# A change to a kernel

A Trainium2 kernel in raw Bass. Each change is traced through the code before it is run; then its result is given, and at the end why.

## The inputs

From the reference program:

~~~python
kernel_name = 'mk_audio_tower_d1_tok_audfeat1024_r4_b6c59b'
~~~

The reference program's inputs, by name, type and shape:

~~~text
x: float32 [8, 750, 256]
L0_attn_bind_key: float32 [256]
L0_attn_unbind_key: float32 [256]
L0_attn_gate: float32 [1]
L0_attn_decay: float32 []
L0_ffn_integration_weight: float32 [256]
L0_ffn_mu: float32 [256]
L0_ffn_router_w1: float32 [256, 64]
L0_ffn_router_b1: float32 [64]
L0_ffn_router_w2: float32 [64, 8]
L0_ffn_router_b2: float32 [8]
L0_ffn_halt_w1: float32 [256, 64]
L0_ffn_halt_b1: float32 [64]
L0_ffn_halt_w2: float32 [64, 1]
L0_ffn_halt_b2: float32 [1]
L0_ffn_expert_w1: float32 [8, 512, 64]
L0_ffn_expert_b1: float32 [8, 64]
L0_ffn_expert_w2: float32 [8, 64, 768]
L0_ffn_expert_b2: float32 [8, 768]
L0_ffn_shared_w1: float32 [512, 64]
L0_ffn_shared_b1: float32 [64]
L0_ffn_shared_w2: float32 [64, 768]
L0_ffn_shared_b2: float32 [768]
L0_ffn_shared_weight: float32 []
L0_ffn_refine_w1: float32 [256, 512]
L0_ffn_refine_b1: float32 [512]
L0_ffn_refine_w2: float32 [512, 256]
L0_ffn_refine_b2: float32 [256]
~~~

## The kernel

This version passes the check below. Parts that the changes do not touch are left out, as marked.

~~~python
import concourse.bass as bass
from concourse import mybir
from contextlib import ExitStack
P = 128
BATCH, SEQ, D = 8, 750, 256
SEG, DIL = 256, 2
NS = -(-SEQ // SEG)
NT = BATCH * NS
TAIL = (SEQ - (NS - 1) * SEG + DIL - 1) // DIL
E, HID, REF = 8, 64, 512
KD = D // P
EC = E * HID // P
PC = EC - 1
ORDER = [1, 2, 3, 4, 5, 6, 0, 7]
REP, NREP = 36, 4
MR = (NREP - 1) * REP + E
BR = 3
NX = 2 * NS
LN_EPS = 1e-5
_KEPT = [[("ident", P), ("part", 6), ("decay", 1), ("gate", 1), ("sw", 1), ("b1r", 1),
          ("w2r", E), ("b2r", E), ("mu", D), ("iw", D), ("rb2", D), ("w2h", 1), ("b1e", EC), ("b1s", 1),
          ("rb1", REF // P), ("hb2", 1), ("w1r", KD * HID)],
         [("w1s", 2 * KD * P), ("w1e", 2 * KD * E * HID)],
         [("r1", KD * REF)]]
_STAGED = [[("bind", KD * D), ("unbind", KD * D)],
           [("expand", EC * P), ("w2a", 3 * 3 * D), ("w2b", 3 * 3 * D)],
           [("r2", REF // P * D), ("w2e", PC * 3 * D)]]
_ALL = sum(_KEPT + _STAGED, [])
def _columns(groups):
    return sum(n for group in groups for _, n in group)
def _offsets():
    at, out = 0, {}
    for name, n in _ALL:
        out[name] = (at, n)
        at += n
    return out
OFF = _offsets()
NKEPT, NSTAGED = _columns(_KEPT), _columns(_STAGED)
TAN, RB = BR * BR * D, BR * D
NWORK = NS * (TAN + RB) + 3 * BR * D + 2 * D
class Tile:
    def __init__(self, b, s, low=None):
        self.b, self.s = b, s
        self.n = b * NS + s
        self.low = self.n if low is None else low
        self.x, self.turn = self.n % NX, self.n // NX
    def at(self, k):
        q, s = divmod(self.s + k, NS)
        return Tile(self.b + q, s, self.low + k)
    def exists(self):
        return not isinstance(self.n, int) or 0 <= self.n < NT
def passed(eng, sem, tile, back=0, per=1, step=None):
    step = per if step is None else step
    if tile.low - back < 0:
        assert isinstance(tile.n, int)
        return
    eng.wait_ge(sem, (tile.n - back) * per + step)
PARTS = [slice(0, 2), slice(2, EC)]
ENDS = [slice(0, HID), slice(HID, P)]
def audio_layer(nc, x, params, out):
    fp32, f32r, bf16 = mybir.dt.float32, mybir.dt.float32r, mybir.dt.bfloat16
    u32 = mybir.dt.uint32
    ALU, ACT, AX = mybir.AluOpType, mybir.ActivationFunctionType, mybir.AxisListType
    ctx = ExitStack()
    with ctx:
        def sb(name, shape, dt=fp32):
            return ctx.enter_context(nc.sbuf_tensor(name, shape, dt))
        def ps(name, cols):
            return ctx.enter_context(nc.psum_tensor(name, [P, cols], fp32))
        def sem(name):
            return ctx.enter_context(nc.semaphore(name))
        par = sb("par", [P, NKEPT])
        work = sb("work", [P, NWORK])
        def pv(name, rows=P):
            a, n = OFF[name]
            return par[0:rows, a:a + n]
        def staged(name, rows=P):
            a, n = OFF[name]
            return work[0:rows, a - NKEPT:a - NKEPT + n]
        ident = pv("ident")
# ... lines 81 to 83 left out
        w1s = pv("w1s").rearrange("p (k c m) -> p k c m", k=2 * KD, c=1)
# ... lines 85 to 88 left out
        SK = HID + 2
# ... lines 90 to 112 left out
        acc = work[:, w0:w0 + 2 * D].rearrange("p (a d) -> p a d", a=2)
# ... lines 114 to 136 left out
        xf = [sb(f"xf{s}", [P, D]) for s in range(NS)]
        u0 = [sb(f"u0{s}", [P, D]) for s in range(NS)]
        base = [sb(f"base{s}", [P, D]) for s in range(NS)]
        xfT = sb("xfT", [P, KD, P])
# ... lines 141 to 161 left out
        th2 = sb("th2", [P, NS])
        nh = sb("nh", [P, 1])
        h2c = sb("h2c", [P, 1])
        vu = [sb(f"vu{s}", [P, 2, D]) for s in range(NS)]
        x1 = [sb(f"x1{s}", [P, D]) for s in range(NS)]
        x1T = sb("x1T", [P, 2 * KD, P])
        t1 = sb("t1", [P, D])
        both = sb("both", [P, 2, D])
# ... lines 170 to 172 left out
        rgp = [sb(f"rg_{w}", [P, REF // P, P], f32r) for w in ("hi", "lo")]
        y = [sb(f"y{s}", [P, D]) for s in range(NS)]
        ctl = [ps("ctl0", 1024), ps("ctl1", 1024)]
        refined = ctl[0][:, 3 * D:4 * D]
        pa = ps("pa", 512)
        pb = ps("pb", 512)
        cd = ps("cd", 1024)
        pc, pd = cd[:, 0:512], cd[:, 512:1024]
        par_in = [sem(f"par_in{i}") for i in range(len(_KEPT))]
        stage_in = [sem(f"stage_in{i}") for i in range(len(_STAGED))]
        x_in = [sem(f"x_in{s}") for s in range(NX)]
        y_out = [sem(f"y_out{s}") for s in range(NS)]
        pad_zero, set_dve, set_act, set_pe, set_pool = (
            sem(n) for n in ("pad_zero", "set_dve", "set_act", "set_pe", "set_pool"))
        dve_link = sem("dve_link")
        (xT_ps, score_ps, eT_ps, att_ps, xnT_ps, retr_ps, xfT_ps, rh_ps, lg_ps, mT_ps, me_ps, s1_ps, e1_ps,
         halt1_ps, u1_ps, x1T_ps, s2_ps, e2_ps, halt2_ps, u2_ps, x2T_ps, rl1_ps, rl2_ps) = (
            sem(n) for n in ("xT_ps score_ps eT_ps att_ps xnT_ps retr_ps xfT_ps rh_ps lg_ps mT_ps me_ps s1_ps "
                             "e1_ps halt1_ps u1_ps x1T_ps s2_ps e2_ps halt2_ps u2_ps x2T_ps rl1_ps rl2_ps").split())
        (xT_sb, ex_sb, eT_sb, xfT_sb, rh_sb, tw_sb, mT_sb, me_sb, s1_sb, e1_sb, th1_sb, u1_sb, x1T_sb, s2_sb,
         e2_sb, th2_sb, u2_sb, x2T_sb, rg_sb, sp1_sb, sp2_sb, gh1_sb, gh2_sb,
         rgh_sb, eb1_sb, eb2_sb) = (
            sem(n) for n in ("xT_sb ex_sb eT_sb xfT_sb rh_sb tw_sb mT_sb me_sb s1_sb e1_sb th1_sb u1_sb x1T_sb "
                             "s2_sb e2_sb th2_sb u2_sb x2T_sb rg_sb sp1_sb sp2_sb gh1_sb gh2_sb rgh_sb eb1_sb eb2_sb").split())
        (smax_v, mv1_v, xn_v, scan_v, mv2_v, xf_v, dif_v, mask_v, hm1_v, x1_v, hm2_v,
         x2_v, y_v, gl1_v, gl2_v, pq1_v, sl1_v, sl2_v, en1_v, en2_v) = (
            sem(n) for n in ("smax_v mv1_v xn_v scan_v mv2_v xf_v dif_v mask_v hm1_v x1_v hm2_v "
                             "x2_v y_v gl1_v gl2_v pq1_v sl1_v sl2_v en1_v en2_v").split())
        vpe1_g, rs1_g, hx_g, vpe2_g, rs2_g, u0_g, bs_g, base_g, hl1_g, hl2_g, u1_g, rgl_g = (
            sem(n) for n in "vpe1_g rs1_g hx_g vpe2_g rs2_g u0_g bs_g base_g hl1_g hl2_g u1_g rgl_g".split())
        block = ctx.enter_context(nc.Block())
        def pairs(tile, j, c):
            return mexp[tile.s][:, :, :].rearrange("p (c j) m -> p j c m", j=2)[:, j, c, :]
        def run(slot):
            for t in range(-3, NT + 3):
                slot(Tile(t // NS, t % NS))
        @block.sync
        def _(sp):
            def load(groups, i, dst, first, done):
                a = _columns(groups[0:i])
                z = a + _columns(groups[i:i + 1])
                sp.dma_start(dst[:, a:z], params[:, first + a:first + z]).then_inc(done[i], 16)
            x_pairs = x.rearrange("(r two) d -> r (two d)", two=DIL)
            load(_STAGED, 0, work, NKEPT, stage_in)
            load(_KEPT, 0, par, 0, par_in)
            for s in range(2):
                sp.dma_start(xa[s][:, :], x_pairs[s * P:(s + 1) * P, 0:D]).then_inc(x_in[s], 16)
            load(_STAGED, 1, work, NKEPT, stage_in)
            load(_STAGED, 2, work, NKEPT, stage_in)
            load(_KEPT, 1, par, 0, par_in)
            load(_KEPT, 2, par, 0, par_in)
            sp.wait_ge(pad_zero, 1)
            def slot(t):
                z, o = t.at(4), t.at(-3)
                if z.exists() and z.low > 1:
                    rows = TAIL if z.s == NS - 1 else P
                    passed(sp, att_ps, z, back=NX)
                    src = x_pairs[bass.ds(z.b * (SEQ // DIL) + z.s * P, rows), 0:D]
                    sp.dma_start(xa[z.x][0:rows, :], src).then_inc(x_in[z.x], 16)
                if o.exists():
                    passed(sp, y_v, o)
                    sp.dma_start(out[bass.ds(o.n * P, P), :], y[o.s][:, :]).then_inc(y_out[o.s], 16)
# ... lines 235 to 238 left out
        def _(pool):
            TT = nc.gpsimd.tensor_tensor
# ... lines 241 to 247 left out
            r2m = staged("r2").rearrange("p (c m) -> p c m", c=REF // P)
            TT(r2m, r2m, pv("iw").unsqueeze(1).to_broadcast([P, REF // P, D]), ALU.mult).then_inc(set_pool, 1)
            pool.wait_ge(set_pool, 3)
            def mask_lo(tile, j, done, gl_v, read, back):
                passed(pool, gl_v, tile)
                passed(pool, me_sb, tile, per=2, step=j + 1)
                passed(pool, read, tile, back=back, per=BR, step=j + 2)
                for c in [slice(0, 2), slice(2, PC)] if j == 0 else [slice(0, PC)]:
                    TT(hm[1][:, j, c, :], gl[:, c, :], pairs(tile, j, c), ALU.mult).then_inc(done, 1)
            def slot(t):
                f, n, m, o = t.at(1), t.at(-1), t.at(-2), t.at(-3)
                if t.exists():
                    for j in range(2):
                        mask_lo(t, j, hl1_g, gl1_v, *((u2_ps, 2) if m.exists() else (u1_ps, 1)))
                if o.exists():
                    passed(pool, rgh_sb, o)
# ... lines 264 to 273 left out
                if m.exists():
                    passed(pool, x1_v, m)
                    TT(vu[m.s][:, 1, :], x1[m.s][:, :], pv("mu"), ALU.subtract).then_inc(u1_g, 1)
                if t.exists():
                    passed(pool, y_v, t, back=NS)
# ... lines 279 to 291 left out
                if f.exists():
                    passed(pool, xf_v, f)
                    passed(pool, x1_v, f, back=NS)
                    TT(u0[f.s][:, :], xf[f.s][:, :], pv("mu"), ALU.subtract).then_inc(u0_g, 1)
                    if f.low == 0:
                        pool.wait_ge(set_act, 3)
# ... lines 298 to 303 left out
        def _(pe):
# ... lines 305 to 311 left out
            pe.wait_ge(par_in[0], 16)
            def hidden(dst, rows, w, chunks, rhs, nk, done=None):
                for c in chunks:
                    for q in range(nk):
                        last = mm(dst[0:rows, c * P:(c + 1) * P], w[:, q, c, :], rhs[:, q, :],
                                  start=(q == 0), stop=(q == nk - 1))
                if done is not None:
                    last.then_inc(done, 1)
            def shared_control(dst, sab, done, ncols):
                for a in range(0, ncols, 512):
                    z = min(ncols, a + 512)
                    mm(dst[:, a:z], sab[:, 0, :], w2sa[:, a:z], start=True, stop=False)
                    last = mm(dst[:, a:z], sab[0:SK, 1, :], w2sb[:, a:z], start=False, stop=True)
                last.then_inc(done, 1)
            def spans(ncols):
                return [(a, min(ncols, a + 512)) for a in range(0, ncols, 512)]
            def expert_hi(dst, j, tile, hi_v, a, z):
                for c in range(PC):
                    if j == 0 and a == 0 and c == 2:
                        passed(pe, hi_v, tile, per=3, step=2)
                    for i in range(2):
                        mm(dst[:, a:z], hm[0][:, j, c, :], w2e[i][:, c, a:z], start=(c == 0 and i == 0), stop=False)
            def expert_end(dst, j, tile, end_v, ncols):
                passed(pe, end_v, tile, per=2, step=j + 1)
                for a, z in spans(ncols):
                    mm(dst[:, a:z], hm[0][:, j, PC, :], w2a[:, 1 + j, a:z], start=False, stop=False)
            def expert_lo(dst, j, tile, lo_g, end_sb, done, ncols):
                rows = MR if j == 0 else P
                passed(pe, lo_g, tile, per=3, step=2 * j + 1)
                for a, z in spans(ncols):
                    for c in range(PC):
                        if j == 0 and a == 0 and c == 2:
                            passed(pe, lo_g, tile, per=3, step=2)
                        mm(dst[:, a:z], hm[1][:, j, c, :], w2e[0][:, c, a:z], start=False, stop=False)
                passed(pe, end_sb, tile, per=2, step=j + 1)
                for a, z in spans(ncols):
                    last = mm(dst[:, a:z], end[tile.s][0:rows, j, :], w2b[0:rows, 1 + j, a:z], start=False, stop=True)
                last.then_inc(done, 1)
            def expert_control(dst, j, tile, hi_v, end_v, lo_g, end_sb, done, ncols):
                for a, z in spans(ncols):
                    expert_hi(dst, j, tile, hi_v, a, z)
                expert_end(dst, j, tile, end_v, ncols)
                expert_lo(dst, j, tile, lo_g, end_sb, done, ncols)
            def slot(t):
                z, f, n, m, o = t.at(3), t.at(1), t.at(-1), t.at(-2), t.at(-3)
                if t.exists():
                    passed(pe, s1_sb, t)
                    mm(pb[:, 0:1], sh1[:, :], pv("w2h"), start=True, stop=True).then_inc(halt1_ps, 1)
                    passed(pe, mT_sb, t)
                    both = maskT[:, :, :].rearrange("e j m -> e (j m)")
                    for c in range(EC):
                        last = mm(cd[:, 2 * c * P:2 * (c + 1) * P], expandb[:, c, :], both, start=True, stop=True)
                        if c % 2:
                            last.then_inc(me_ps, 1)
# ... lines 366 to 369 left out
                    if m.exists():
                        passed(pe, u2_sb, m, per=BR, step=2)
                    else:
                        passed(pe, u1_sb, t, back=1, per=BR)
                    shared_control(ctl[0], sab1, u1_ps, 2 * D)
                if o.exists():
                    hidden(ctl[1][:, 512:1024], P, r1, range(EC // 2, EC), x2T, KD, rl1_ps)
                if f.exists():
                    passed(pe, ex_sb, f)
                    if t.exists():
                        passed(pe, me_sb, t, per=2, step=1)
                    else:
                        passed(pe, xT_sb, f)
                    nc.tensor.transpose(pc[:, 0:P], ex[:, :], ident).then_inc(eT_ps, 1)
                if t.exists():
                    if t.low == 0:
                        pe.wait_ge(set_pool, 4)
                    passed(pe, hm1_v, t, per=3, step=1)
                    if m.exists():
                        passed(pe, u2_sb, m, per=BR)
                    else:
                        passed(pe, u1_sb, t, back=1, per=BR, step=2)
                    expert_hi(ctl[1], 0, t, hm1_v, 0, 2 * D)
                if f.exists():
                    passed(pe, eT_sb, f)
                    if t.exists():
                        passed(pe, me_sb, t, per=2)
                    else:
                        passed(pe, smax_v, f.at(1))
                    mm(pd[:, 0:D], eT[:, :], xa[f.x][:, :], start=True, stop=True).then_inc(att_ps, 1)
                if t.exists():
                    passed(pe, hm1_v, t, per=3)
                    passed(pe, u1_sb, t, per=BR, step=1)
                    expert_hi(ctl[0], 1, t, hm1_v, 0, 2 * D)
                    expert_end(ctl[1], 0, t, en1_v, 2 * D)
                    expert_lo(ctl[1], 0, t, hl1_g, eb1_sb, u1_ps, 2 * D)
                    expert_end(ctl[0], 1, t, en1_v, 2 * D)
                    expert_lo(ctl[0], 1, t, hl1_g, eb1_sb, u1_ps, 2 * D)
                if o.exists():
                    passed(pe, rgh_sb, o)
                    passed(pe, y_v, o, back=1)
                    for w in range(2):
                        for c in range(REF // P):
                            mm(refined, rgp[0][:, c, :], r2[w][:, c, :], start=(w == 0 and c == 0), stop=False)
                if n.exists():
                    passed(pe, x1_v, n)
                    if f.exists():
                        passed(pe, eT_sb, f)
                    elif t.exists():
                        passed(pe, me_sb, t, per=2)
                    else:
                        passed(pe, x2T_sb, n, back=2)
                    for q in range(2 * KD):
                        src = (x1[n.s] if q < KD else vu[n.s][:, 0, :])[:, (q % KD) * P:(q % KD + 1) * P]
                        last = nc.tensor.transpose(pc[:, q * P:(q + 1) * P], src, ident)
                    last.then_inc(x1T_ps, 1)
                if o.exists():
                    passed(pe, rgl_g, o)
                    for c in range(REF // P):
                        last = mm(refined, rgp[1][:, c, :], r2[0][:, c, :], start=False, stop=(c == REF // P - 1))
                    last.then_inc(rl2_ps, 1)
                if z.exists():
                    pe.wait_ge(x_in[z.x], 16 * (z.turn + 1))
                    if n.exists():
                        passed(pe, x1T_sb, n)
                    elif f.exists():
                        passed(pe, eT_sb, f)
                    for q in range(KD):
                        last = nc.tensor.transpose(pc[:, q * P:(q + 1) * P], xa[z.x][:, q * P:(q + 1) * P], ident)
                    last.then_inc(xT_ps, 1)
                if n.exists():
                    passed(pe, x1T_sb, n)
                    if t.exists():
                        passed(pe, th1_sb, t)
                    else:
                        passed(pe, th2_sb, n, back=1)
                    hidden(pb, P, w1s, range(1), x1T, 2 * KD, s2_ps)
                if z.exists():
                    passed(pe, xT_sb, z)
                    if f.exists():
                        passed(pe, mv1_v, f)
                    else:
                        passed(pe, smax_v, z, back=1)
                    for q in range(KD):
                        last = mm(pd[:, 0:P], xT[:, q, :], xT[:, q, :], start=(q == 0), stop=(q == KD - 1))
                    last.then_inc(score_ps, 1)
                if f.exists():
                    passed(pe, xn_v, f)
                    if z.exists():
                        passed(pe, xT_sb, z)
                    elif n.exists():
                        passed(pe, x1T_sb, n)
                    for q in range(KD):
                        last = nc.tensor.transpose(pc[:, q * P:(q + 1) * P], xn[:, q * P:(q + 1) * P], ident)
                    last.then_inc(xnT_ps, 1)
                if n.exists():
                    if t.exists():
                        passed(pe, e1_sb, t, per=2)
                    else:
                        passed(pe, e2_sb, n, back=1, per=2)
                    hidden(pa, P, w1e, range(EC), x1T, 2 * KD, e2_ps)
                if n.exists():
                    passed(pe, sl2_v, n)
                    if t.exists():
                        passed(pe, u1_sb, t, per=BR, step=2)
                    else:
                        passed(pe, u2_sb, n, back=1, per=BR)
                    passed(pe, rg_sb, n, back=2)
                    shared_control(ctl[1], sab2, u2_ps, 3 * D)
                    mm(pb[:, 0:1], sh2[:, :], pv("w2h"), start=True, stop=True).then_inc(halt2_ps, 1)
                if f.exists():
                    if f.low == 0:
                        pe.wait_ge(set_dve, 1)
                    passed(pe, scan_v, f)
                    if z.exists():
                        passed(pe, smax_v, z)
                    else:
                        passed(pe, mv1_v, f)
                    for q in range(KD):
                        last = mm(pd[:, 0:D], holo[f.s][:, q, :], mix[:, q, :], start=(q == 0), stop=(q == KD - 1))
                    last.then_inc(retr_ps, 1)
                if n.exists():
                    passed(pe, hm2_v, n, per=3, step=1)
                    if t.exists():
                        passed(pe, u1_sb, t, per=BR)
                    else:
                        passed(pe, u2_sb, n, back=1, per=BR, step=2)
                    if o.exists():
                        passed(pe, y_v, o)
                    expert_control(ctl[0], 0, n, hm2_v, en2_v, hl2_g, eb2_sb, u2_ps, 3 * D)
                if n.exists():
                    passed(pe, hm2_v, n, per=3)
                    passed(pe, u2_sb, n, per=BR, step=1)
                    expert_hi(ctl[1], 1, n, hm2_v, 0, 512)
                if f.exists():
                    passed(pe, xf_v, f)
                    for q in range(KD):
                        last = nc.tensor.transpose(pc[:, q * P:(q + 1) * P], xf[f.s][:, q * P:(q + 1) * P], ident)
                    last.then_inc(xfT_ps, 1)
                if n.exists():
                    expert_hi(ctl[1], 1, n, hm2_v, 512, 3 * D)
                    expert_end(ctl[1], 1, n, en2_v, 3 * D)
                if f.exists():
                    passed(pe, xfT_sb, f)
                    passed(pe, mv2_v, f)
                    hidden(pd, HID, w1r, range(1), xfT, KD, rh_ps)
                    if f.low == 0:
                        pe.wait_ge(par_in[1], 16)
                    if n.exists():
                        passed(pe, th2_sb, n)
                    else:
                        passed(pe, th1_sb, f, back=1)
                    hidden(pb, P, w1s, range(1), xfT, KD, s1_ps)
                    if n.exists():
                        passed(pe, e2_sb, n, per=2)
                    else:
                        passed(pe, e1_sb, f, back=1, per=2)
                    hidden(pa, P, w1e, range(1), xfT, KD)
                    passed(pe, rh_sb, f)
                    mm(pd[:, 0:E], rh[:, :], pv("w2r", HID), start=True, stop=True).then_inc(lg_ps, 1)
                if n.exists():
                    expert_lo(ctl[1], 1, n, hl2_g, eb2_sb, u2_ps, 3 * D)
                if m.exists():
                    passed(pe, x2_v, m)
                    if f.exists():
                        passed(pe, xfT_sb, f)
                    elif n.exists():
                        passed(pe, x1T_sb, n)
                    else:
                        passed(pe, x2T_sb, m, back=1)
                    for q in range(KD):
                        last = nc.tensor.transpose(pc[:, q * P:(q + 1) * P], x2[:, q * P:(q + 1) * P], ident)
                    last.then_inc(x2T_ps, 1)
                if f.exists():
                    hidden(pa, P, w1e, range(1, EC), xfT, KD, e1_ps)
                    if f.low == 0:
                        pe.wait_ge(set_act, 2)
                    passed(pe, mask_v, f)
                    if m.exists():
                        passed(pe, x2T_sb, m)
                    else:
                        passed(pe, xfT_sb, f)
                    for j in range(2):
                        last = mm(pc[0:MR, j * P:(j + 1) * P], mask[:, j, 0:MR], identb[:, :], start=True, stop=True)
                    last.then_inc(mT_ps, 1)
                if m.exists():
                    passed(pe, x2T_sb, m)
                    if n.exists():
                        passed(pe, u2_sb, n, per=BR)
                    else:
                        passed(pe, rg_sb, m, back=1)
                    hidden(ctl[1][:, 512:1024], P, r1, range(EC // 2), x2T, KD)
            run(slot)
        @block.scalar
        def _(act):
            AF = nc.scalar.activation
# ... lines 566 to 568 left out
            def constants():
                AF(identb[:, :], ident, ACT.Copy)
                act.wait_ge(stage_in[1], 16)
                AF(expandb[:, :, :].rearrange("p c m -> p (c m)"), staged("expand", E), ACT.Copy)
                AF(w2b[:, :, :].rearrange("p c m -> p (c m)"), staged("w2b"), ACT.Copy)
                AF(w2a[:, :, :].rearrange("p c m -> p (c m)"), staged("w2a"), ACT.Copy).then_inc(set_act, 1)
            def state(dst, cols, tile, ps_sem, done, read):
                passed(act, ps_sem, tile)
                passed(act, read, tile, back=1)
                AF(dst[:, :, :].rearrange("p k m -> p (k m)"), pc[:, 0:cols], ACT.Copy).then_inc(done, 1)
            def shared_units(tile, s_ps, s_sb, sh, sab, halt_ps, sl_v):
                passed(act, s_ps, tile)
                passed(act, halt_ps, tile, back=1)
                passed(act, sl_v, tile, back=1)
                AF(sh[:, :], pb[:, 0:P], ACT.Gelu, bias=pv("b1s"))
                AF(sab[0:HID, :, :], pb[0:HID, 0:P].unsqueeze(1).to_broadcast([HID, 2, P]), ACT.Gelu,
                   bias=pv("b1s", HID)).then_inc(s_sb, 1)
            def expert_units(tile, e_ps, e_sb):
                passed(act, e_ps, tile)
                for c in range(EC):
                    a = OFF["b1e"][0] + c
                    last = AF(ge[:, c, :], pa[:, c * P:(c + 1) * P], ACT.Gelu, bias=par[:, a:a + 1])
                    if c % (EC // 2) == EC // 2 - 1:
                        last.then_inc(e_sb, 1)
            def hi_part(tile, e_sb, gh_sb):
                passed(act, e_sb, tile, per=2)
                AF(gh[:, :, :], ge[:, :, :], ACT.Copy).then_inc(gh_sb, 1)
            def end_hi(tile, j, hi_v, done):
                passed(act, hi_v, tile, per=3, step=2 + j)
                r = ENDS[j]
                AF(end[tile.s][r, j, :], hm[0][r, j, PC, :].bitcast(fp32), ACT.Copy).then_inc(done, 1)
            def unit(tile, j, done, ps_sem, ctl_t, kinds):
                passed(act, ps_sem, tile, per=BR, step=j + 1)
                AF(tan[tile.s][:, 1:kinds, j, :],
                   ctl_t[:, D:kinds * D].rearrange("p (a d) -> p a d", a=kinds - 1), ACT.Tanh, scale=0.5)
                AF(rb[tile.s][:, j, :], ctl_t[:, 0:D], ACT.Copy).then_inc(done, 1)
            def slot(t):
                z, e, f, n, m, o = t.at(3), t.at(2), t.at(1), t.at(-1), t.at(-2), t.at(-3)
                if t.exists():
                    passed(act, en2_v, t, back=NS, per=2)
                    passed(act, hl2_g, t, back=NS, per=3)
                    for i, (lo, hi) in enumerate(((0, 4), (4, 8))):
                        passed(act, me_ps, t, per=2, step=i + 1)
                        AF(mexp[t.s][:, lo:hi, :].rearrange("p c m -> p (c m)"), cd[:, lo * P:hi * P],
                           ACT.Copy).then_inc(me_sb, 1)
                        if i == 0:
                            hi_part(t, e1_sb, gh1_sb)
                    passed(act, dif_v, t)
                    AF(tw[:, :], dif[:, :], ACT.Tanh, scale=0.5).then_inc(tw_sb, 1)
                    if t.low == 0:
# ... lines 619 to 621 left out
                    unit(t, 0, u1_sb, u1_ps, ctl[0], 2)
                    end_hi(t, 0, hm1_v, eb1_sb)
                if f.exists():
                    passed(act, eT_ps, f)
                    passed(act, att_ps, f, back=1)
                    AF(eT[:, :], pc[:, 0:P], ACT.Copy).then_inc(eT_sb, 1)
                    if f.low == 0:
                        constants()
                if t.exists():
                    passed(act, halt1_ps, t)
                    AF(th1[:, t.s:t.s + 1], pb[:, 0:1], ACT.Tanh, scale=0.5, bias=hb2h).then_inc(th1_sb, 1)
                    end_hi(t, 1, hm1_v, eb1_sb)
                if o.exists():
                    passed(act, rl1_ps, o)
                    passed(act, rgl_g, o, back=1)
                    for c in range(REF // P):
                        a = OFF["rb1"][0] + c
                        last = AF(rg[:, c, :], ctl[1][:, 512 + c * P:512 + (c + 1) * P], ACT.Gelu,
                                  bias=par[:, a:a + 1])
                    last.then_inc(rg_sb, 1)
                    passed(act, rg_sb, o)
                    passed(act, rl2_ps, o, back=1)
                    AF(rgp[0][:, :, :], rg[:, :, :], ACT.Copy).then_inc(rgh_sb, 1)
                if t.exists():
                    unit(t, 1, u1_sb, u1_ps, ctl[1], 2)
                nc.scalar.preload_act_table_set("exp_and_others")
                if e.exists():
                    passed(act, smax_v, e)
                    passed(act, eT_ps, e, back=1)
                    AF(ex[:, :], sc[:, :], ACT.Exp, scale=-1.0, bias=nmx[:, e.s:e.s + 1],
                       accum_out=esum[:, e.s:e.s + 1]).then_inc(ex_sb, 1)
                nc.scalar.preload_act_table_set("gelu_and_others")
                if t.exists():
                    unit(t, 2, u1_sb, u1_ps, ctl[0], 2)
                if n.exists():
                    state(x1T, 2 * D, n, x1T_ps, x1T_sb, e2_ps)
                if z.exists():
                    passed(act, xT_ps, z)
                    AF(xT[:, :, :].rearrange("p k m -> p (k m)"), pc[:, 0:D], ACT.Copy).then_inc(xT_sb, 1)
                if n.exists():
                    shared_units(n, s2_ps, s2_sb, sh2, sab2, halt2_ps, sl2_v)
                nc.scalar.preload_act_table_set("softplus")
                if m.exists():
                    passed(act, u2_sb, m, per=BR)
                    AF(rb[m.s][:, :, :], rb[m.s][:, :, :], ACT.Softplus).then_inc(sp2_sb, 1)
                if t.exists():
                    passed(act, u1_sb, t, per=BR)
                    passed(act, x1_v, t, back=1)
                    AF(pq[:, :, 0, :], rb[t.s][:, :, :], ACT.Softplus).then_inc(sp1_sb, 1)
                nc.scalar.preload_act_table_set("gelu_and_others")
                if n.exists():
                    if t.exists():
                        passed(act, hm1_v, t, per=3)
                        passed(act, gl1_v, t)
                    else:
                        passed(act, hm2_v, n, back=1, per=3)
                        passed(act, gl2_v, n, back=1)
                    expert_units(n, e2_ps, e2_sb)
                    hi_part(n, e2_sb, gh2_sb)
                    passed(act, pq1_v, n)
                    unit(n, 0, u2_sb, u2_ps, ctl[1], 3)
                    for j in range(2):
                        end_hi(n, j, hm2_v, eb2_sb)
                if f.exists() and f.low == 0:
                    act.wait_ge(set_pool, 3)
                    AF(r2[0][:, :, :].rearrange("p c m -> p (c m)"), staged("r2"), ACT.Copy)
                    AF(w2e[0][:, :, :].rearrange("p c m -> p (c m)"), staged("w2e"), ACT.Copy).then_inc(set_act, 1)
                if n.exists():
                    passed(act, halt2_ps, n)
                    AF(th2[:, n.s:n.s + 1], pb[:, 0:1], ACT.Tanh, scale=0.5, bias=hb2h).then_inc(th2_sb, 1)
                    unit(n, 1, u2_sb, u2_ps, ctl[0], 3)
                if f.exists():
                    state(xfT, D, f, xfT_ps, xfT_sb, e1_ps)
                if f.exists():
                    passed(act, rh_ps, f)
# ... lines 697 to 699 left out
                if m.exists():
                    state(x2T, D, m, x2T_ps, x2T_sb, rl1_ps)
                if n.exists():
                    unit(n, 2, u2_sb, u2_ps, ctl[1], 3)
                if f.exists():
                    passed(act, mT_ps, f)
                    passed(act, u2_ps, f, back=NS, per=BR)
                    AF(end[f.s][0:MR, :, :], pc[0:MR, 0:2 * P].rearrange("p (j m) -> p j m", j=2), ACT.Copy)
                    AF(maskT[:, :, :].rearrange("p j m -> p (j m)"), pc[0:E, 0:2 * P], ACT.Copy).then_inc(mT_sb, 1)
                    if n.exists():
                        passed(act, hm2_v, n, per=3)
                        passed(act, gl2_v, n)
                    else:
                        passed(act, hm1_v, f, back=1, per=3)
                        passed(act, gl1_v, f, back=1)
                    expert_units(f, e1_ps, e1_sb)
            run(slot)
        @block.vector
        def _(dve):
            V = nc.vector
            links = [0]
            def link(ins):
                links[0] += 1
                ins.then_inc(dve_link, 1)
                dve.wait_ge(dve_link, links[0])
# ... lines 725 to 752 left out
            def split_shared():
                dve.wait_ge(set_act, 2)
                low = spare.rearrange("p (k m) -> p k m", k=3)
                link(V.tensor_tensor(spare, staged("w2b"), w2b[:, :, :].rearrange("p k m -> p (k m)").bitcast(fp32),
                                     ALU.subtract))
                for k in range(3):
                    last = V.tensor_scalar(low[:, k, :], low[:, k, :], part[3 + k], None, ALU.mult)
                link(last)
                for k in range(3):
                    last = V.scalar_tensor_tensor(w2b[:, k, :], w2b[:, k, :].bitcast(fp32), part[k], low[:, k, :],
                                                  ALU.mult, ALU.add)
                last.then_inc(set_dve, 1)
            def shared_lo(tile, s_sb, sh, sab, done):
                passed(dve, s_sb, tile)
                V.tensor_tensor(sab[HID:P, 0, :], sh[0:HID, :], sab[0:HID, 0, :].bitcast(fp32), ALU.subtract).then_inc(done, 1)
            def mask_hi(tile, j, e_sb, done, read, back):
                passed(dve, read, tile, back=back, per=BR, step=j + 2)
                for i, c in enumerate(PARTS if j == 0 else [slice(0, EC)]):
                    passed(dve, me_sb, tile, per=2, step=i + j + 1)
                    passed(dve, e_sb, tile, per=2, step=i + j + 1)
                    V.tensor_tensor(hm[0][:, j, c, :], ge[:, c, :], pairs(tile, j, c), ALU.mult).then_inc(done, 1)
            def end_lo(tile, j, gl_v, hi_v, done):
                passed(dve, gl_v, tile)
                passed(dve, hi_v, tile, per=3, step=2 + j)
                r = ENDS[j]
                V.tensor_tensor(hm[0][ENDS[1 - j], j, PC, :], gl[r, PC, :], mexp[tile.s][r, 2 * PC + j, :],
                                ALU.mult).then_inc(done, 1)
            def part_lo(tile, gh_sb, gl_v, read, back):
                passed(dve, gh_sb, tile)
                passed(dve, read, tile, back=back, per=3)
                V.tensor_tensor(gl[:, :, :], ge[:, :, :], gh[:, :, :].bitcast(fp32), ALU.subtract).then_inc(gl_v, 1)
            def output(o):
                passed(dve, rl2_ps, o)
                passed(dve, base_g, o)
                if o.b > 0:
                    dve.wait_ge(y_out[o.s], 16 * o.b)
                V.tensor_tensor(y[o.s][:, :], refined, base[o.s][:, :], ALU.add).then_inc(y_v, 1)
            def slot(t):
                z, f, n, m, o = t.at(3), t.at(1), t.at(-1), t.at(-2), t.at(-3)
                if t.exists():
                    last_ps, last_g, back = (u2_ps, hl2_g, 2) if m.exists() else (u1_ps, hl1_g, 1)
                    mask_hi(t, 0, e1_sb, hm1_v, last_ps, back)
                    mask_hi(t, 1, e1_sb, hm1_v, last_ps, back)
                    part_lo(t, gh1_sb, gl1_v, last_g, back)
                    for j in range(2):
                        end_lo(t, j, gl1_v, hm1_v, en1_v)
                if n.exists():
                    passed(dve, pq1_v, n)
                    link(V.tensor_scalar(acc[:, :, :], pq[:, 0, :, :], w3[n.s][:, 0:1], None, ALU.mult))
                    for j in range(1, BR):
                        link(V.scalar_tensor_tensor(acc[:, :, :], pq[:, j, :, :], w3[n.s][:, j:j + 1], acc[:, :, :],
                                                    ALU.mult, ALU.add))
                    passed(dve, th1_sb, n)
                    link(V.tensor_scalar(nh[:, :], th1[:, n.s:n.s + 1], -0.5, -0.5, ALU.mult, ALU.add))
                    passed(dve, u0_g, n)
                    link(V.scalar_tensor_tensor(vu[n.s][:, :, :], acc[:, :, :], nh[:, :],
                                                u0[n.s][:, :].unsqueeze(1).to_broadcast([P, 2, D]), ALU.mult, ALU.mult))
                    V.scalar_tensor_tensor(x1[n.s][:, :], vu[n.s][:, 1, :], 0.05, xf[n.s][:, :], ALU.mult,
                                           ALU.add).then_inc(x1_v, 1)
                if t.exists():
                    passed(dve, tw_sb, t)
                    V.tensor_scalar(w3[t.s][:, 1:2], tw[:, :], homsw, homsw, ALU.mult, ALU.add)
                    link(V.tensor_scalar(w3[t.s][:, 2:3], tw[:, :], nomsw, homsw, ALU.mult, ALU.add))
                if f.exists():
                    passed(dve, ex_sb, f)
                    link(V.reciprocal(rinv[:, :], esum[:, f.s:f.s + 1]))
                    passed(dve, att_ps, f)
                    passed(dve, hx_g, f, back=1)
                    link(V.tensor_scalar(h[:, :], pd[:, 0:D], rinv[:, :], None, ALU.mult))
                    link(V.bn_stats(st[:, :], h[:, :]))
                    passed(dve, rs1_g, f, back=1)
                    V.bn_aggr(mv1[:, :], st[:, :]).then_inc(mv1_v, 1)
                if f.exists():
                    passed(dve, rs1_g, f)
                    passed(dve, mv1_v, f)
                    passed(dve, xnT_ps, f, back=1)
                    V.tensor_scalar(xn[:, :], h[:, :], mv1[:, 0:1], rs1[:, :], ALU.subtract,
                                    ALU.mult).then_inc(xn_v, 1)
                if m.exists():
                    passed(dve, u2_sb, m, per=BR)
                    for j in range(BR):
# ... lines 834 to 838 left out
                if z.exists():
                    passed(dve, score_ps, z)
                    passed(dve, ex_sb, z, back=1)
                    V.tensor_scalar(sc[:, :], pd[:, 0:P], -float(D) ** -0.5, None, ALU.mult, ALU.min,
                                    accum_out=nmx[:, z.s:z.s + 1]).then_inc(smax_v, 1)
                if n.exists():
                    shared_lo(n, s2_sb, sh2, sab2, sl2_v)
                if f.exists():
                    passed(dve, xnT_ps, f)
                    for q in range(KD):
                        carry = 0.0 if f.s == 0 else holo[f.s - 1][:, q, P - 1:P]
                        if f.s and q == 0:
                            passed(dve, scan_v, f, back=1)
                        last = V.tensor_tensor_scan(holo[f.s][:, q, :], decays[:, :], pc[:, q * P:(q + 1) * P], carry,
                                                    ALU.mult, ALU.add)
                    last.then_inc(scan_v, 1)
                if m.exists():
                    V.scalar_tensor_tensor(tan[m.s][:, 0, :, :], tan[m.s][:, 2, :, :], 1.0, gw[:, :, :], ALU.add, ALU.mult)
# ... lines 857 to 859 left out
                if n.exists():
                    if t.exists():
                        mask_hi(n, 0, e2_sb, hm2_v, u1_ps, -1)
                        part_lo(n, gh2_sb, gl2_v, hl1_g, -1)
                        end_lo(n, 0, gl2_v, hm2_v, en2_v)
                        mask_hi(n, 1, e2_sb, hm2_v, u1_ps, -1)
                        end_lo(n, 1, gl2_v, hm2_v, en2_v)
                    else:
                        mask_hi(n, 0, e2_sb, hm2_v, u2_ps, 1)
                        part_lo(n, gh2_sb, gl2_v, hl2_g, 1)
                        end_lo(n, 0, gl2_v, hm2_v, en2_v)
                        mask_hi(n, 1, e2_sb, hm2_v, u2_ps, 1)
                        end_lo(n, 1, gl2_v, hm2_v, en2_v)
                if f.exists():
                    passed(dve, retr_ps, f)
# ... lines 875 to 877 left out
                    link(V.bn_stats(st[:, :], h2[:, :]))
                    V.bn_aggr(mv2[:, :], st[:, :]).then_inc(mv2_v, 1)
                if m.exists():
                    link(V.tensor_tensor(both[:, :, :], both[:, :, :], tan[m.s][:, 0:2, 2, :], ALU.add))
                if f.exists():
                    passed(dve, rs2_g, f)
                    passed(dve, mv2_v, f)
                    V.tensor_scalar(xf[f.s][:, :], h2[:, :], mv2[:, 0:1], rs2[:, :], ALU.subtract,
                                    ALU.mult).then_inc(xf_v, 1)
                    if f.low == 0:
                        split_shared()
# ... lines 889 to 899 left out
                if f.exists():
# ... lines 901 to 913 left out
                    for j in range(2):
                        last = V.scalar_tensor_tensor(
                            mask[:, j, :].rearrange("p (r m) -> p r m", r=NREP)[:, :, 0:E],
                            place[:, :].unsqueeze(1).to_broadcast(copies), float(j + 1),
                            chosen[:, :].unsqueeze(1).to_broadcast(copies), ALU.is_equal, ALU.mult)
                    last.then_inc(mask_v, 1)
                    link(V.scalar_tensor_tensor(side[:, :], place[:, :], 1.5, chosen[:, :], ALU.subtract, ALU.mult))
                    passed(dve, tw_sb, f, back=1)
                    V.scalar_tensor_tensor(side[:, :], lg[:, :], -2.0, side[:, :], ALU.mult, ALU.mult,
                                           accum_out=dif[:, :]).then_inc(dif_v, 1)
                    shared_lo(f, s1_sb, sh1, sab1, sl1_v)
                if t.exists():
# ... lines 926 to 929 left out
def _pack(i):
# ... lines 931 to 963 left out
    twice = lambda w: np.tile(w, (P // HID, 1))
# ... lines 965 to 981 left out
def kernel(**inputs):
# ... lines 983 to 989 left out
    args = [nc.dram_tensor(n, a.shape, _mybir.dt.from_np(a.dtype), kind="ExternalInput").ap()
            for n, a in arrays.items()]
    out = nc.dram_tensor("out_dram", (NT * P, D), _mybir.dt.float32, kind="ExternalOutput").ap()
# ... lines 993 to 996 left out
~~~

## The check

Each version is built for the chip and then run in the instruction-level simulator with its race detector on. The run must end, and the outputs must be finite and agree with the reference within bounds. A version can fail by a data race, a semaphore race, a deadlock, NaN or inf, wrong values, a read of memory that it has not written, or a refusal by the build. The simulator fills memory that was never written with NaN and refuses most reads of bytes that still belong to an earlier tile.

## Change 1, to the kernel above

~~~diff
--- before.py
+++ after.py
@@ -194,9 +194,9 @@
          rgh_sb, eb1_sb, eb2_sb) = (
             sem(n) for n in ("xT_sb ex_sb eT_sb xfT_sb rh_sb tw_sb mT_sb me_sb s1_sb e1_sb th1_sb u1_sb x1T_sb "
                              "s2_sb e2_sb th2_sb u2_sb x2T_sb rg_sb sp1_sb sp2_sb gh1_sb gh2_sb rgh_sb eb1_sb eb2_sb").split())
-        (smax_v, mv1_v, xn_v, scan_v, mv2_v, xf_v, dif_v, mask_v, hm1_v, x1_v, hm2_v,
+        (smax_v, mv1_v, xn_v, scan_v, mv2_v, xf_v, dif_v, mask_v, hm1_v, vu_v, x1_v, hm2_v,
          x2_v, y_v, gl1_v, gl2_v, pq1_v, sl1_v, sl2_v, en1_v, en2_v) = (
-            sem(n) for n in ("smax_v mv1_v xn_v scan_v mv2_v xf_v dif_v mask_v hm1_v x1_v hm2_v "
+            sem(n) for n in ("smax_v mv1_v xn_v scan_v mv2_v xf_v dif_v mask_v hm1_v vu_v x1_v hm2_v "
                              "x2_v y_v gl1_v gl2_v pq1_v sl1_v sl2_v en1_v en2_v").split())
         vpe1_g, rs1_g, hx_g, vpe2_g, rs2_g, u0_g, bs_g, base_g, hl1_g, hl2_g, u1_g, rgl_g = (
             sem(n) for n in "vpe1_g rs1_g hx_g vpe2_g rs2_g u0_g bs_g base_g hl1_g hl2_g u1_g rgl_g".split())
@@ -412,6 +412,14 @@
                         for c in range(REF // P):
                             mm(refined, rgp[0][:, c, :], r2[w][:, c, :], start=(w == 0 and c == 0), stop=False)
                 if n.exists():
+                    passed(pe, vu_v, n)
+                    if t.exists():
+                        passed(pe, th1_sb, t)
+                    else:
+                        passed(pe, th2_sb, n, back=1)
+                    for q in range(KD):
+                        last = nc.tensor.transpose(pb[:, q * P:(q + 1) * P], vu[n.s][:, 0, q * P:(q + 1) * P], ident)
+                    last.then_inc(x1T_ps, 1)
                     passed(pe, x1_v, n)
                     if f.exists():
                         passed(pe, eT_sb, f)
@@ -419,31 +427,31 @@
                         passed(pe, me_sb, t, per=2)
                     else:
                         passed(pe, x2T_sb, n, back=2)
-                    for q in range(2 * KD):
-                        src = (x1[n.s] if q < KD else vu[n.s][:, 0, :])[:, (q % KD) * P:(q % KD + 1) * P]
-                        last = nc.tensor.transpose(pc[:, q * P:(q + 1) * P], src, ident)
+                    for q in range(KD):
+                        last = nc.tensor.transpose(pc[:, q * P:(q + 1) * P], x1[n.s][:, q * P:(q + 1) * P], ident)
                     last.then_inc(x1T_ps, 1)
                 if o.exists():
                     passed(pe, rgl_g, o)
                     for c in range(REF // P):
                         last = mm(refined, rgp[1][:, c, :], r2[0][:, c, :], start=False, stop=(c == REF // P - 1))
                     last.then_inc(rl2_ps, 1)
+                if n.exists():
+                    passed(pe, x1T_sb, n, per=2, step=1)
+                    for q in range(KD, 2 * KD):
+                        mm(pb[:, 0:P], w1s[:, q, 0, :], x1T[:, q, :], start=(q == KD), stop=False)
+                    passed(pe, x1T_sb, n, per=2)
+                    for q in range(KD):
+                        last = mm(pb[:, 0:P], w1s[:, q, 0, :], x1T[:, q, :], start=False, stop=(q == KD - 1))
+                    last.then_inc(s2_ps, 1)
                 if z.exists():
                     pe.wait_ge(x_in[z.x], 16 * (z.turn + 1))
                     if n.exists():
-                        passed(pe, x1T_sb, n)
+                        passed(pe, x1T_sb, n, per=2)
                     elif f.exists():
                         passed(pe, eT_sb, f)
                     for q in range(KD):
                         last = nc.tensor.transpose(pc[:, q * P:(q + 1) * P], xa[z.x][:, q * P:(q + 1) * P], ident)
                     last.then_inc(xT_ps, 1)
-                if n.exists():
-                    passed(pe, x1T_sb, n)
-                    if t.exists():
-                        passed(pe, th1_sb, t)
-                    else:
-                        passed(pe, th2_sb, n, back=1)
-                    hidden(pb, P, w1s, range(1), x1T, 2 * KD, s2_ps)
                 if z.exists():
                     passed(pe, xT_sb, z)
                     if f.exists():
@@ -458,7 +466,7 @@
                     if z.exists():
                         passed(pe, xT_sb, z)
                     elif n.exists():
-                        passed(pe, x1T_sb, n)
+                        passed(pe, x1T_sb, n, per=2)
                     for q in range(KD):
                         last = nc.tensor.transpose(pc[:, q * P:(q + 1) * P], xn[:, q * P:(q + 1) * P], ident)
                     last.then_inc(xnT_ps, 1)
@@ -534,7 +542,7 @@
                     if f.exists():
                         passed(pe, xfT_sb, f)
                     elif n.exists():
-                        passed(pe, x1T_sb, n)
+                        passed(pe, x1T_sb, n, per=2)
                     else:
                         passed(pe, x2T_sb, m, back=1)
                     for q in range(KD):
@@ -654,7 +662,10 @@
                 if t.exists():
                     unit(t, 2, u1_sb, u1_ps, ctl[0], 2)
                 if n.exists():
-                    state(x1T, 2 * D, n, x1T_ps, x1T_sb, e2_ps)
+                    passed(act, e2_ps, n, back=1)
+                    for i, (k, src) in enumerate(((KD, pb), (0, pc))):
+                        passed(act, x1T_ps, n, per=2, step=i + 1)
+                        AF(x1T[:, k:k + KD, :].rearrange("p k m -> p (k m)"), src[:, 0:D], ACT.Copy).then_inc(x1T_sb, 1)
                 if z.exists():
                     passed(act, xT_ps, z)
                     AF(xT[:, :, :].rearrange("p k m -> p (k m)"), pc[:, 0:D], ACT.Copy).then_inc(xT_sb, 1)
@@ -805,8 +816,10 @@
                     passed(dve, th1_sb, n)
                     link(V.tensor_scalar(nh[:, :], th1[:, n.s:n.s + 1], -0.5, -0.5, ALU.mult, ALU.add))
                     passed(dve, u0_g, n)
-                    link(V.scalar_tensor_tensor(vu[n.s][:, :, :], acc[:, :, :], nh[:, :],
-                                                u0[n.s][:, :].unsqueeze(1).to_broadcast([P, 2, D]), ALU.mult, ALU.mult))
+                    V.scalar_tensor_tensor(vu[n.s][:, :, :], acc[:, :, :], nh[:, :],
+                                           u0[n.s][:, :].unsqueeze(1).to_broadcast([P, 2, D]), ALU.mult,
+                                           ALU.mult).then_inc(vu_v, 1)
+                    passed(dve, vu_v, n)
                     V.scalar_tensor_tensor(x1[n.s][:, :], vu[n.s][:, 1, :], 0.05, xf[n.s][:, :], ALU.mult,
                                            ALU.add).then_inc(x1_v, 1)
                 if t.exists():
~~~

### Trace

1. The diff, hunk by hunk.
- Names: `vu_v` joins the DVE semaphore tuple and its name string.
- PE: for tile n, wait `vu_v`, then `th1_sb` (or `th2_sb` back 1), transpose `vu[n.s][:, 0, :]` into `pb[:, 0:256]`, and increment `x1T_ps`.
- PE: the `pc` transposes shrink to the `x1` half with a second `x1T_ps` increment. The s2 product is split, moved before the z block, and gated by `x1T_sb` at 2n+1 and 2n+2. The old s2 block goes.
- PE: three `x1T_sb` waits become `per=2` (z, xn and x2T transposes).
- ACT: `state(x1T, ...)` becomes two copies, `pb` to `x1T[:, 2:4]` and `pc` to `x1T[:, 0:2]`.
- DVE: the `link` around the `vu` write becomes `.then_inc(vu_v, 1)` plus `passed(dve, vu_v, n)`.

2. Do the names line up? Tuple and string both place `vu_v` between `hm1_v` and `x1_v`, so every name keeps its own semaphore. The printed allocations total 3+3+6+3+5+1+23+26+20+12 = 102, and one more is 103. The Trainium skill (Trainium Kernel Development and Optimization) gives 256 per core. There is room.

3. Does DVE lose an order with the `link`? The old link waited for the `vu` write before `x1` read `vu[n.s][:, 1, :]`. The new wait is `vu_v >= n+1`: 1 for n=0, 13 for n=12, 24 for n=23. DVE alone increments `vu_v`, once per tile, on the writing instruction, so the wait proves that write complete. `links[0]` is counted inside `link`, so dropping one call drops both an increment and a count, and later `dve_link` values still match. Earlier reads of `acc`, `nh` and `u0` belong to the same instruction and are covered too.

4. Are the bytes PE now reads early really final? `vu[n.s][:, 0, :]` is written by the DVE instruction carrying `vu_v`, and PE waits `n+1`. Pool writes only `vu[m.s][:, 1, :]`, after `x1_v`, while PE reads half 0: disjoint. The `x1` transposes still follow `x1_v`. For slot reuse at n+3, DVE must pass `th1_sb` of n+3. PE issues that tile's s1 and halt products well after these transposes, and ACT answers them through `s1_ps` and `halt1_ps`. The old read is therefore ordered first.

5. Is `pb` free when the transposes write it? In slot t=1 (n=0), PE first writes `pb[:, 0:1]` for `halt1_ps` of tile 1. ACT reads it into `th1` and raises `th1_sb` to 2. The new code waits `th1_sb >= 2` before transposing. The s1 reads of tile 1 precede that on ACT, since PE needed `s1_sb` for the halt product. In slot t=12, n=11, the wait is 13. In slot t=24, n=23, t does not exist: the wait is `th2_sb >= (23-1)+1 = 23`, the last `pb` read, of tile 22. No s1 was issued in slot 23 because f=24 is absent. The bank is idle in all three.

6. Does the s2 product overwrite a transpose not yet copied? PE writes `pb[:, 0:128]` only after `x1T_sb >= 2n+1`, which sits on the ACT copy reading `pb[:, 0:256]`. No later ACT read touches `pb` until `s2_ps`. The second ACT copy reads `pc`, another bank: `ctl` fills four banks, `pa` one, `pb` one, `cd` two, exactly eight, with `pc` and `pd` one bank each. So PE writing `pb` beside ACT reading `pc` is no bank conflict.

7. Is the accumulation right? Could bits left by the transposes spoil it? The first product, q=2, has `start=(q == KD)`. The Trainium skill (PSUM) says that this clears the bank's written bits over the quadrants written and overwrites. q=3, 0, 1 add, and q=1 stops and carries `s2_ps`. Each q pairs `w1s[:, q, 0, :]` with `x1T[:, q, :]`. Quarters 2 and 3 hold vu and come from `pb`; 0 and 1 hold x1 and come from `pc`, as before. Only the order of the fp32 sum differs, in the shared unit.

8. `x1T` hazards. ACT waits `e2_ps` of n-1 before either copy. That increment ends `hidden(pa, P, w1e, range(EC), x1T, ...)`, the last reader, after s2 on PE. The skill page on TensorE says that matmuls complete in program order, so s2's reads are covered. The q=2,3 products wait for copy one, the q=0,1 products for copy two, and the later e2 product inherits the full wait.

9. Semaphore counts. `x1T_ps`: two per tile, ACT waits 1, 2 for n=0; 23, 24 for n=11; 47, 48 for n=23. `x1T_sb`: two per tile, same values at PE. All increments of each come from one engine in order. The z wait, the xn fallback and the x2T fallback use `per=2` and reach 2n+2. No printed wait keeps the one-per-tile count. Omitted lines cannot be checked for one.

10. `pc` reuse. The x1 transposes keep their waits on `eT_sb`, `me_sb` or `x2T_sb`. Next, xT for z writes `pc` after `x1T_sb >= 2n+2`, when the second copy is done. If z is absent but f exists, xn waits the same count. At the very end the x2T transposes do.

11. Can the earlier waits close a cycle? PE now needs `th1_sb` of t before the x1 transposes. Before `th1`, ACT needs `me_ps`, `dif_v`, the first `u1_ps`, `eT_ps` of f, `att_ps` of f-1 and `halt1_ps`; PE has issued all of them above this point. DVE reaches `vu` through `mask_hi`, `part_lo` and `end_lo` of t, `pq1_v`, `th1_sb` of n and `u0_g`, the prerequisites `x1_v` already had. ACT reaches the copies after `unit(t, 1)`, `ex` of e and `unit(t, 2)`. The third `u1_ps` is already issued, and `smax_v` of e came from the previous slot's z. `rgh_sb` for o needs `rl1_ps`, issued early in the slot, and `rl2_ps` of the tile before. PE then waits for copies whose two transposes it has issued. The old z block also waited for `x1T_sb`, so s2 ahead of it adds no new demand. The omitted t.low == 0 lines on ACT run when n is absent, so PE's new wait is absent there.

12. Operand legality: four 128x128 fp32 transposes, `pb` using 256 of 512 columns; ACT copies PSUM to SBUF with `[128, 256]` on both sides, and `x1T[:, 2:4, :]` flattens contiguously. TensorE writes only PSUM. Nothing objectionable.

13. Weighing: no printed line leaves an access open. The riskiest new access is the vu transpose into `pb`, shared with halt1 and s2. It is closed before by `passed(pe, th1_sb, t)` and after by `passed(pe, x1T_sb, n, per=2, step=1)`. The residue is an unseen `x1T_ps` or `x1T_sb` wait in omitted lines. The forecast is a pass.

Verdict before the run: it passes the check (chance of passing: 90 in 100).

### Result

The version passed the check. It also gave the right result on a Trainium2 chip.

## Why change 1 passed

A near version failed with a data race:

~~~text
PsumBankConflict: PSUM bank conflict (core 0): Activation READ(cd) and the earlier PE WRITE(cd) both use PSUM bank 6, partitions 0-31, and nothing orders them: the earlier instruction is PE instruction #130 and engine Activation is only synchronized with PE instructions through #128.
Prior Instruction I-1359 :  PE Matmult out=[dt.float32@cd_set+128:[[1024, 128], [1, 128]]] in=[dt.float32@par_set:[[4645, 128], [1, 128]], dt.float32@x10_set+128:[[256, 128], [1, 128]]] start_tensor_calc=True stop_tensor_calc=True is_transpose=True tile_size=(128, 128) tile_position=(0, 0)  update:S[x1T_ps]++1
[cut]
~~~

From that version to this one (the hunks that bear on the fault; one other is left out):

~~~diff
--- before.py
+++ after.py
@@ -414,4 +414,12 @@
                 if n.exists():
                     passed(pe, vu_v, n)
+                    if t.exists():
+                        passed(pe, th1_sb, t)
+                    else:
+                        passed(pe, th2_sb, n, back=1)
+                    for q in range(KD):
+                        last = nc.tensor.transpose(pb[:, q * P:(q + 1) * P], vu[n.s][:, 0, q * P:(q + 1) * P], ident)
+                    last.then_inc(x1T_ps, 1)
+                    passed(pe, x1_v, n)
                     if f.exists():
                         passed(pe, eT_sb, f)
@@ -420,9 +428,4 @@
                     else:
                         passed(pe, x2T_sb, n, back=2)
-                    for q in range(KD, 2 * KD):
-                        src = vu[n.s][:, 0, (q - KD) * P:(q - KD + 1) * P]
-                        last = nc.tensor.transpose(pc[:, q * P:(q + 1) * P], src, ident)
-                    last.then_inc(x1T_ps, 1)
-                    passed(pe, x1_v, n)
                     for q in range(KD):
                         last = nc.tensor.transpose(pc[:, q * P:(q + 1) * P], x1[n.s][:, q * P:(q + 1) * P], ident)
@@ -664,9 +663,8 @@
                     unit(t, 2, u1_sb, u1_ps, ctl[0], 2)
                 if n.exists():
-                    for i, k in enumerate((KD, 0)):
+                    passed(act, e2_ps, n, back=1)
+                    for i, (k, src) in enumerate(((KD, pb), (0, pc))):
                         passed(act, x1T_ps, n, per=2, step=i + 1)
-                        passed(act, e2_ps, n, back=1)
-                        AF(x1T[:, k:k + KD, :].rearrange("p k m -> p (k m)"), pc[:, k * P:(k + KD) * P],
-                           ACT.Copy).then_inc(x1T_sb, 1)
+                        AF(x1T[:, k:k + KD, :].rearrange("p k m -> p (k m)"), src[:, 0:D], ACT.Copy).then_inc(x1T_sb, 1)
                 if z.exists():
                     passed(act, xT_ps, z)
~~~

The easiest place to break is the early copy of the `vu` half. ACT now reads it after the first `x1T_ps` increment, while PE goes straight on to transpose `x1` into `pc`. This version puts the `vu` half in `pb`, so the two engines use different banks. The four `ctl` banks and `pa` come first, then `pb` as bank 5, with `pc` as bank 6, which agrees with the message. ACT reads `pc` only at `step=i + 1` = 2, after the `x1` transposes.

The near version kept both halves in `pc`. Its first ACT copy waited only for the first `x1T_ps` increment. The message names PE #130, a transpose of `x10_set+128` into `cd_set+128` that raises `x1T_ps`: the last `x1` transpose of tile 0. Activation was synchronized only through #128, likely the last `vu` transpose. Disjoint columns do not help, because the Trainium skill (PSUM) makes the conflict one of bank and quadrant.

In `pb`, `passed(pe, th1_sb, t)`, or `th2_sb` of the preceding tile at the end, puts the new write after earlier reads. `passed(pe, x1T_sb, n, per=2, step=1)` holds the s2 product until ACT has copied. The code and the skill page settle the case, and the near run confirms the rule.

The trace in hindsight. The forecast was right. Step 6 decided it: `pb` and `pc` are separate banks, and s2 writes `pb` only after the first copy. Step 5 supplied the wait before the transposes. The recounts hold: 102 semaphores before and 103 after, waits 23 and 24 for n=11, 47 and 48 for n=23, and 23 for `th2_sb`.

Step 11 is false in "PE has issued all of them": `dif_v` is incremented by DVE, in the preceding slot. Its list before `th1` also leaves out `hm1_v`, which `end_hi(t, 0, hm1_v, eb1_sb)` waits for; DVE raises it early in the slot. The conclusion stands.

Steps 4 and 9 depended partly on left-out lines. The passing run settles the doubt about an unseen old-count wait, and the chip result was right.

To carry over. When one PSUM handoff is split so that ACT copies the first half while PE still produces the second, check that the halves lie in different banks or different quadrants, and that the newly used bank is guarded both before its first write and before its next.
